# Schedule and PSUM rework of the fused attention and FFN kernel: extra ring banks before the first FFN accumulation, sum of squares moved to GpSimd, weight split and residual add cut into pieces

A Trainium2 kernel in raw Bass, reviewed for correctness before it was run.

## The reference

~~~python
import numpy as np
import jax
import jax.numpy as jnp
def _softmax(x, axis=-1):
    return jax.nn.softmax(x, axis=axis)
def _gelu(x):
    return jax.nn.gelu(x, approximate=True)
def _silu(x):
    return jax.nn.silu(x)
def _sigmoid(x):
    return jax.nn.sigmoid(x)
def _layernorm(x, axis=-1, eps=1e-05):
    m = jnp.mean(x, axis=axis, keepdims=True)
    v = jnp.var(x, axis=axis, keepdims=True)
    return (x - m) / jnp.sqrt(v + eps)
def _scatter_add(tgt, idx, src, axis=0):
    return tgt.at[idx].add(src)
def _segment_sum(src, seg, n):
    return jax.ops.segment_sum(src, seg, n)
kernel_name = 'mk_sandwich_d1_jaxref_r8_631e5f'
def setup_inputs(seed: int=0):
    np.random.seed(seed)
    _w = jnp.asarray
    def _L0_attn_setup():
        import jax, jax.numpy as jnp
        import numpy as np
        B, N, E, HD = (4, 256, 256, 128)
        E2 = 2 * E
        EPS = 1e-06
        key = jax.random.key(seed)
        ks = jax.random.split(key, 7)
        s = 0.02
        return {'x': jax.random.normal(ks[0], (B, N, E), dtype=jnp.float32), 'Wq1': jax.random.normal(ks[1], (E, HD), dtype=jnp.float32) * s, 'Wq2': jax.random.normal(ks[2], (HD, E2), dtype=jnp.float32) * s, 'Wk1': jax.random.normal(ks[3], (E, HD), dtype=jnp.float32) * s, 'Wk2': jax.random.normal(ks[4], (HD, E2), dtype=jnp.float32) * s, 'Wv': jax.random.normal(ks[5], (E, E2), dtype=jnp.float32) * s, 'Wo': jax.random.normal(ks[6], (E2, E), dtype=jnp.float32) * s, 'norm_w': jnp.ones((E2,), dtype=jnp.float32)}
    _L0_attn_in = _L0_attn_setup()
    def _L0_ffn_setup():
        import jax, jax.numpy as jnp
        import numpy as np
        N_BLOCKS = 6
        DIM = 256
        HIDDEN = 4 * DIM
        LN_EPS = 1e-05
        W_SCALE = 0.02
        def _block(x, w1, b1, w2, b2):
            h = jax.nn.gelu(jnp.einsum('bsd,hd->bsh', x, w1) + b1, approximate=False)
            return jnp.einsum('bsh,dh->bsd', h, w2) + b2 + x
        def _layernorm(x, g, b):
            mu = jnp.mean(x, axis=-1, keepdims=True)
            var = jnp.mean(jnp.square(x - mu), axis=-1, keepdims=True)
            return (x - mu) * jax.lax.rsqrt(var + LN_EPS) * g + b
        key = jax.random.key(seed)
        ks = jax.random.split(key, 4)
        x = jax.random.normal(ks[0], (4, 256, DIM), dtype=jnp.float32)
        W1 = jax.random.normal(ks[1], (N_BLOCKS, HIDDEN, DIM), dtype=jnp.float32) * W_SCALE
        B1 = jnp.zeros((N_BLOCKS, HIDDEN), dtype=jnp.float32)
        W2 = jax.random.normal(ks[2], (N_BLOCKS, DIM, HIDDEN), dtype=jnp.float32) * W_SCALE
        B2 = jnp.zeros((N_BLOCKS, DIM), dtype=jnp.float32)
        LN_G = jnp.ones((N_BLOCKS - 1, DIM), dtype=jnp.float32)
        LN_B = jnp.zeros((N_BLOCKS - 1, DIM), dtype=jnp.float32)
        return {'x': x, 'W1': W1, 'B1': B1, 'W2': W2, 'B2': B2, 'LN_G': LN_G, 'LN_B': LN_B}
    _L0_ffn_in = _L0_ffn_setup()
    _d = {'L0_attn_x': _L0_attn_in['x'], 'L0_attn_Wq1': _L0_attn_in['Wq1'], 'L0_attn_Wq2': _L0_attn_in['Wq2'], 'L0_attn_Wk1': _L0_attn_in['Wk1'], 'L0_attn_Wk2': _L0_attn_in['Wk2'], 'L0_attn_Wv': _L0_attn_in['Wv'], 'L0_attn_Wo': _L0_attn_in['Wo'], 'L0_attn_norm_w': _L0_attn_in['norm_w'], 'L0_ffn_W1': _L0_ffn_in['W1'], 'L0_ffn_B1': _L0_ffn_in['B1'], 'L0_ffn_W2': _L0_ffn_in['W2'], 'L0_ffn_B2': _L0_ffn_in['B2'], 'L0_ffn_LN_G': _L0_ffn_in['LN_G'], 'L0_ffn_LN_B': _L0_ffn_in['LN_B']}
    _x0 = _d['L0_attn_x']
    _d['L0_attn_x'] = jax.random.normal(jax.random.fold_in(jax.random.key(seed), 1), (4, 512, 256), dtype=_x0.dtype)
    del _x0
    return _d
def reference(L0_attn_x, L0_attn_Wq1, L0_attn_Wq2, L0_attn_Wk1, L0_attn_Wk2, L0_attn_Wv, L0_attn_Wo, L0_attn_norm_w, L0_ffn_W1, L0_ffn_B1, L0_ffn_W2, L0_ffn_B2, L0_ffn_LN_G, L0_ffn_LN_B):
    def _L0_attn_ref(x, Wq1, Wq2, Wk1, Wk2, Wv, Wo, norm_w):
        import jax, jax.numpy as jnp
        import numpy as np
        B, N, E, HD = (4, 256, 256, 128)
        E2 = 2 * E
        EPS = 1e-06
        q = jax.nn.silu(x @ Wq1 @ Wq2)
        log_f_raw = x @ Wk1 @ Wk2
        v = x @ Wv
        f = jax.nn.sigmoid(log_f_raw)
        log_f = jax.nn.log_sigmoid(f)
        a = jnp.exp(log_f)
        k = 1.0 - a
        def combine(c1, c2):
            a1, b1 = c1
            a2, b2 = c2
            return (a1 * a2, a2 * b1 + b2)
        _, h = jax.lax.associative_scan(combine, (a, k * v), axis=1)
        out = q * h
        out = out * jax.lax.rsqrt(jnp.mean(out * out, axis=-1, keepdims=True) + EPS)
        out = out * norm_w
        return out @ Wo
    def _L0_ffn_ref(x, W1, B1, W2, B2, LN_G, LN_B):
        import jax, jax.numpy as jnp
        import numpy as np
        N_BLOCKS = 6
        DIM = 256
        HIDDEN = 4 * DIM
        LN_EPS = 1e-05
        W_SCALE = 0.02
        def _block(x, w1, b1, w2, b2):
            h = jax.nn.gelu(jnp.einsum('bsd,hd->bsh', x, w1) + b1, approximate=False)
            return jnp.einsum('bsh,dh->bsd', h, w2) + b2 + x
        def _layernorm(x, g, b):
            mu = jnp.mean(x, axis=-1, keepdims=True)
            var = jnp.mean(jnp.square(x - mu), axis=-1, keepdims=True)
            return (x - mu) * jax.lax.rsqrt(var + LN_EPS) * g + b
        for i in range(N_BLOCKS):
            x = _block(x, W1[i], B1[i], W2[i], B2[i])
            if i < N_BLOCKS - 1:
                x = _layernorm(x, LN_G[i], LN_B[i])
        return x
    x = L0_attn_x
    x = x + _layernorm(_L0_attn_ref(_layernorm(x, axis=-1), L0_attn_Wq1, L0_attn_Wq2, L0_attn_Wk1, L0_attn_Wk2, L0_attn_Wv, L0_attn_Wo, L0_attn_norm_w), axis=-1)
    x = x + _layernorm(_L0_ffn_ref(_layernorm(x, axis=-1), L0_ffn_W1, L0_ffn_B1, L0_ffn_W2, L0_ffn_B2, L0_ffn_LN_G, L0_ffn_LN_B), axis=-1)
    return x
_drawn_inputs = setup_inputs
def setup_inputs(seed=0):
    import zlib
    import numpy as np
    out = dict(_drawn_inputs(seed))
    spreads = {'L0_attn_norm_w': (1.0, 0.2),
     'L0_ffn_B1': (0.0, 0.1),
     'L0_ffn_B2': (0.0, 0.1),
     'L0_ffn_LN_G': (1.0, 0.2),
     'L0_ffn_LN_B': (0.0, 0.1)}
    factors = {'L0_attn_Wk1': 6.352, 'L0_attn_Wk2': 6.374}
    for name, (base, spread) in spreads.items():
        noise = np.random.default_rng([zlib.crc32(name.encode()), seed]).standard_normal(out[name].shape)
        drawn = base * np.exp(spread * noise) if base else spread * noise
        out[name] = jnp.asarray(drawn.astype(out[name].dtype))
    for name, factor in factors.items():
        out[name] = (out[name] * factor).astype(out[name].dtype)
    return out
~~~

## The kernel before

This version passed the check below.

~~~python
import numpy as np
import concourse.bass as bass
from concourse import mybir
from contextlib import ExitStack
NT = 4
NB = 6
TOK = 512
LAG = 3
RING = 4
XR = 4
HR = 4
SR = 2
EPS_LN = 1e-5
EPS_RMS = 1e-6
A_AT = [0.0, 26.0, 54.0, 94.0]
A_LONG = [26.0, 28.0, 40.0, 40.0]
F_AT = 58.0
F_MIX = 5.1
F_STEP = 2.62
LASTS = {"sync": 0.1, "scalar": 0.55, "vector": 0.6, "gpsimd": 1.2, "tensor": 1.29,
         "_st": 0.34, "_mv": 0.08, "_nm": 0.33, "_rs": 0.96, "_ve": 0.17, "ri": 0.96, "a": 0.6, "f4": 0.34,
         "ms": 0.07, "pev": 0.4, "turn": 0.86, "zk": 0.65, "zq": 0.65, "rms": 0.5, "q": 2.1 + 2.6,
         "mulg": 0.69, "addb": 0.69, "addb2": 0.69, "x1": 2.3, "wp_hi": 0.95, "wp_lo": 2.3, "wv_lo": 2.3,
         "wo_lo": 2.3, "wo_scaled": 1.9, "fin0": 0.34, "fin1": 0.69}
HOP = 0.2
LAND = 2.1
RATE = 3e5
def arrange(queues, ring_free, slot_free, moved):
    todo = {e: sorted(q, key=lambda o: (o[0], o[1])) for e, q in queues.items()}
    order = {e: [] for e in queues}
    clock = {e: 0.0 for e in queues}
    ends, issued = {}, set()
    banks, bank_of, prior = [None] * RING, {}, {}
    slots, slot_of = [None] * XR, {}
    wire = 0.0
    def lasts(e, done):
        if done is None:
            return LASTS[e] if e != "gpsimd" else 0.69
        return LASTS.get(done[0], LASTS.get(done[0][-3:], LASTS[e]))
    def free(places, freed_by):
        found = None
        for i, who in enumerate(places):
            if who is None:
                at = 0.0
            elif freed_by[who] in ends:
                at = ends[freed_by[who]] + HOP
            else:
                continue
            if found is None or at < found[0]:
                found = (at, i)
        return found
    def start(e, o):
        t = clock[e]
        for w in o[2]:
            if w[0] == "after":
                if w[1] not in issued:
                    return None
            elif w[0] == "ring":
                f = free(banks, ring_free)
                if f is None:
                    return None
                t = max(t, f[0])
                if w[1][0] == "turn" and w[1][1:3] not in slot_of:
                    f = free(slots, slot_free)
                    if f is None:
                        return None
            elif w[0] == "slot":
                if w[1:] not in slot_of:
                    return None
            elif w in ends:
                t = max(t, ends[w] + HOP)
            else:
                return None
        return t
    while any(todo.values()):
        best = None
        for e, q in todo.items():
            pick = None
            for o in (q[:1] if e == "sync" else q[:160]):
                t = start(e, o)
                if t is None:
                    continue
                rank = (max(t, clock[e] + 0.05), o[0], o[1])
                if pick is None or rank < pick[0]:
                    pick = (rank, t, o)
            if pick and (best is None or pick[1] < best[1]):
                best = (e, *pick[1:])
        assert best, [(e, q[0][0], q[0][4]) for e, q in todo.items() if q]
        e, t, o = best
        done = o[4]
        for w in o[2]:
            if w[0] == "ring":
                i = free(banks, ring_free)[1]
                prior["ring", done] = banks[i] and ring_free[banks[i]]
                banks[i] = done
                bank_of[done] = i
                if done[0] == "turn" and done[1:3] not in slot_of:
                    i = free(slots, slot_free)[1]
                    prior["slot", *done[1:3]] = slots[i] and slot_free[slots[i]]
                    slots[i] = done[1:3]
                    slot_of[done[1:3]] = i
        clock[e] = t + (0.1 if done in moved else lasts(e, done))
        if done:
            issued.add(done)
            ends[done] = clock[e]
            if done in moved:
                wire = max(wire, clock[e]) + moved[done] / RATE
                ends[done] = wire + LAND
        todo[e].remove(o)
        order[e].append(o)
    return order, bank_of, slot_of, prior
def f_key(g):
    return F_AT + F_MIX * min(g, 16) + F_STEP * max(g - 16, 0)
def sandwich(nc, x, wq1, wk1, wq2, wk2, wv, wo, nw, w1, b1, w2, b2, lng, lnb, ident_in, out):
    f32 = mybir.dt.float32
    f32r = mybir.dt.float32r
    ALU = mybir.AluOpType
    ACT = mybir.ActivationFunctionType
    ctx = ExitStack()
    with ctx:
        def sb(name, shape, dt=f32):
            return ctx.enter_context(nc.sbuf_tensor(name, shape, dt))
        X = sb("X", [128, NT, 4, 256])
        R = sb("R", [128, NT, 4, 256])
        XH = sb("XH", [128, XR, 2, TOK], f32r)
        XL = sb("XL", [128, XR, 2, TOK], f32r)
        WH = sb("WH", [128, 2, 4096], f32r)
        WL = sb("WL", [128, 2, 4096], f32r)
        STG = sb("STG", [128, SR, 1024])
        HF = sb("HF", [128, 3, TOK])
        HH = sb("HH", [128, HR, TOK], f32r)
        HL = sb("HL", [128, HR, TOK], f32r)
        GB = sb("GB", [128, 2, 3, 256])
        B20 = GB[:, 1, 2, :]
        FB = sb("FB", [128, TOK])
        AB = sb("AB", [128, 2, TOK])
        KB = sb("KB", [128, 2, TOK])
        QB = sb("QB", [128, 4, TOK])
        SB = sb("SB", [128, 4, TOK])
        UH = sb("UH", [128, 2, TOK], f32r)
        UL = sb("UL", [128, 2, TOK], f32r)
        OH = sb("OH", [128, 2, TOK], f32r)
        OL = sb("OL", [128, 2, TOK], f32r)
        B1 = sb("B1", [128, NB * 8])
        NW = sb("NW", [128, 4])
        ID = sb("ID", [128, 128])
        ONE = sb("ONE", [128, 1])
        MH = sb("MH", [128, 4])
        ST = sb("ST", [128, NT, 4, 6])
        MV = sb("MV", [128, NT, 4, 2])
        VE = sb("VE", [128, NT, 4])
        RS = sb("RS", [128, NT, 4])
        MS = sb("MS", [128, NT, 4])
        RI = sb("RI", [128, NT, 4])
        BK = [ctx.enter_context(nc.psum_tensor(f"BK{i}", [128, TOK], f32)) for i in range(8)]
        PA = [BK[4], BK[5]]
        ACC = [[BK[6], BK[7]], [BK[4], BK[5]]]
        queues = {e: [] for e in ("sync", "scalar", "vector", "gpsimd", "tensor")}
        sems, place = {}, {}
        ring_free, slot_free = {}, {}
        bank_of, slot_of, moved = {}, {}, {}
        def op(engine, key, waits, emit, done=None, step=1):
            queues[engine].append((key, len(queues[engine]), waits, emit, done, step))
        def product(key, waits, emit, done, freed):
            ring_free[done] = freed
            op("tensor", key, [*waits, ("ring", done)], lambda e: emit(e, bank_of[done]), done)
        def load(key, dst, src, name, waits=(), engine="sync"):
            moved[name] = 4 * int(np.prod(dst.shape))
            op(engine, key, waits, lambda e: e.dma_start(dst, src), name, 16)
        AW = {"q1": 0, "k1": 256, "q2": 512, "k2": 1024, "v": 1536, "o": 2560}
        raw = {"q1": R[:, 3, 0, :], "k1": R[:, 3, 1, :],
               "q2": R[:, 3, 2:4, :].rearrange("p a n -> p (a n)"),
               "k2": R[:, 2, 0:2, :].rearrange("p a n -> p (a n)"),
               "v": R[:, 1, :, :].rearrange("p a n -> p (a n)"),
               "o": STG[:, 0, :]}
        size = {"q1": 256, "k1": 256, "q2": 512, "k2": 512, "v": 1024, "o": 1024}
        srcs = {"q1": wq1, "k1": wk1, "q2": wq2, "k2": wk2, "v": wv, "o": wo}
        for c in range(4):
            load(-100 + c, X[:, 0, c, :], x[0][:, c, :], (f"ldx0{c}",),
                 engine="sync" if c % 2 == 0 else "scalar")
        for w, key in (("q1", -97), ("k1", -96), ("q2", -93), ("k2", -92), ("v", -91)):
            load(key, raw[w], srcs[w], ("ldw_" + w,), engine="scalar" if w in ("q1", "k1") else "sync")
        load(-95, ID[:, :], ident_in, ("ldid",))
        for t in range(1, NT):
            load(-80 + t, X[:, t, :, :], x[t], (f"ldx{t}",))
        load(-85, NW[:, :], nw, ("ldnw",))
        load(-84, raw["o"], srcs["o"], ("ldw_o",))
        load(-70, B1[:, :], b1, ("ldb1",))
        load(-69, B20, b2[0:1, :].to_broadcast([128, 256]), ("ldb2",))
        op("vector", -100, [], lambda e: e.memset(ONE[:, :], 1.0), ("one",))
        op("gpsimd", -100, [], lambda e: e.memset(MH[:, :], -0.5), ("mhalf",))
        def split(key, src, hi, lo, name, ready, hi_waits=(), lo_waits=(), lo_engine="gpsimd"):
            op("scalar", key, [*ready, *hi_waits],
               lambda e: e.activation(hi, src, ACT.Copy), (name + "_hi",))
            op(lo_engine, key + 0.5, [(name + "_hi",), *ready, *lo_waits],
               lambda e: e.tensor_tensor(lo, src, hi.bitcast(f32), ALU.subtract), (name + "_lo",))
        for w, key in (("q1", -60), ("k1", -59), ("q2", -12.6), ("k2", -12.4), ("v", -12.2)):
            a = AW[w]
            split(key, raw[w], WH[:, 1, a:a + size[w]], WL[:, 1, a:a + size[w]], "w" + w,
                  [("ldw_" + w,)], lo_engine="vector" if w in ("q1", "k1") else "gpsimd")
        op("gpsimd", -2, [("ldw_o",), ("ldnw",)],
           lambda e: e.tensor_tensor(STG[:, 0, :].rearrange("p (m n) -> p m n", m=4),
                                     STG[:, 0, :].rearrange("p (m n) -> p m n", m=4),
                                     NW[:, :].unsqueeze(2).to_broadcast([128, 4, 256]), ALU.mult),
           ("wo_scaled",))
        split(0.5, raw["o"], WH[:, 1, 2560:3584], WL[:, 1, 2560:3584], "wo", [("wo_scaled",)])
        def piece(p):
            b, i = (p - 1) // 4, (p - 1) % 4
            src = (w1 if i < 2 else w2)[b][:, (i % 2) * 1024:(i % 2) * 1024 + 1024]
            return b, i, src, 1024 * i
        for p in range(1, 1 + 4 * NB):
            b, i, src, a = piece(p)
            if b == 0:
                key = 10.0 + 10.0 * i
            else:
                key = f_key(32 * (b - 1)) + 12.0 + 14.0 * i
                if b == 1:
                    key = A_AT[3] + A_LONG[3] + 8.0 + 12.0 * i
            slot = p % SR
            freed = []
            if p >= SR:
                prev = p - SR
                freed = [("wo_lo",)] if prev == 0 else [("wp_lo", prev)]
            load(key - 12 if b else -60 + i, STG[:, slot, :], src, (f"ldp{slot}", p), freed)
            if b == 0:
                free = []
            elif b == 1:
                free = [("proj", NT - 1, 3)]
            else:
                free = [("mm2", 4 * (b - 2) + 3, 7)]
            hi, lo = WH[:, b % 2, a:a + 1024], WL[:, b % 2, a:a + 1024]
            op("scalar", key, [(f"ldp{slot}", p), *free],
               lambda e, hi=hi, slot=slot: e.activation(hi, STG[:, slot, :], ACT.Copy), ("wp_hi", p))
            op("gpsimd", key + 1.5, [("wp_hi", p), (f"ldp{slot}", p), *free],
               lambda e, hi=hi, lo=lo, slot=slot: e.tensor_tensor(lo, STG[:, slot, :],
                                                                  hi.bitcast(f32), ALU.subtract),
               ("wp_lo", p))
        for b in range(NB - 1):
            key = -10.0 if b == 0 else f_key(24) if b == 1 else f_key(32 * (b - 1)) + 20
            free = [("addb2", 4 * b - 1)] if b else []
            for i, v in enumerate((lng[b:b + 1, :], lnb[b:b + 1, :], b2[b + 1:b + 2, :])):
                load(key + 0.01 * i, GB[:, b % 2, i, :], v.to_broadcast([128, 256]), (f"ldg{b % 2}", b, i), free)
        def stats(key, name, t, src, ready, gap=0.0):
            for c in range(4):
                op("vector", key + gap * c, [w for w in ready(c)],
                   lambda e, c=c: e.bn_stats(ST[:, t, c, :], src[:, c, :]), (name + "_st", t, c))
            for c in range(4):
                op("vector", key + gap * 4 + 0.01 * c, [(name + "_st", t, c)],
                   lambda e, c=c: e.bn_aggr(MV[:, t, c, :], ST[:, t, c, :]), (name + "_mv", t, c))
            op("gpsimd", key + gap * 4 + 0.5, [(name + "_mv", t, 3)],
               lambda e: e.tensor_scalar(VE[:, t, :], MV[:, t, :, 1], EPS_LN, 1.0, ALU.add, ALU.mult),
               (name + "_ve", t))
            op("gpsimd", key + gap * 4 + 0.6, [(name + "_ve", t), ("mhalf",)],
               lambda e: e.tensor_tensor(RS[:, t, :], VE[:, t, :], MH[:, :], ALU.pow),
               (name + "_rs", t))
        def norm(key, name, t, dst, src, gap=0.0, extra=()):
            for c in range(4):
                op("vector", key + gap * c, [(name + "_rs", t), *extra],
                   lambda e, c=c: e.tensor_scalar(dst[:, c, :], src[:, c, :], MV[:, t, c, 0:1],
                                                  RS[:, t, c:c + 1], ALU.subtract, ALU.mult),
                   (name + "_nm", t, c))
        def turn(key, name, t, ready, last_use, gap=1.2):
            slot_free[name, t] = last_use
            for k in range(2):
                def tr(e, bank, k=k):
                    for c in range(4):
                        m = e.transpose(bank[:, c * 128:(c + 1) * 128], R[:, t, c, k * 128:(k + 1) * 128], ID[:, :])
                    return m
                ev = ("turn", name, t, k)
                product(key + gap * k, [*ready, ("ldid",)], tr, ev, ("xlo", name, t, k))
                op("scalar", key + gap * k + 0.8, [ev, ("slot", name, t)],
                   lambda e, k=k, ev=ev: e.activation(XH[:, slot_of[name, t], k, :], bank_of[ev][:, :], ACT.Copy),
                   ("xhi", name, t, k))
                op("vector", key + gap * k + 1.5, [("xhi", name, t, k), ("slot", name, t)],
                   lambda e, k=k, ev=ev: e.tensor_tensor(XL[:, slot_of[name, t], k, :], bank_of[ev][:, :],
                                                         XH[:, slot_of[name, t], k, :].bitcast(f32), ALU.subtract),
                   ("xlo", name, t, k))
        def xt(name, t, k):
            return XH[:, slot_of[name, t], k, :], XL[:, slot_of[name, t], k, :]
        def mm3(e, dst, pairs, first=True, last=True, fresh=None):
            todo = []
            for (sh, sl), (mh, ml) in pairs:
                todo += [(sl, mh), (sh, ml), (sh, mh)]
            for i, (s, m) in enumerate(todo):
                r = e.matmul(dst, s, m, start=first and i == 0, stop=last and i == len(todo) - 1)
            return r
        def w_att(name, a, n):
            a += AW[name]
            return WH[:, 1, a:a + n], WL[:, 1, a:a + n]
        for t in range(NT):
            A, LONG = A_AT[t], A_LONG[t]
            x_in = (lambda c: [(f"ldx0{c}",)]) if t == 0 else (lambda c, t=t: [(f"ldx{t}",)])
            stats(A - 16, "l1", t, X[:, t], x_in, 0.5)
            raw_done = {0: [], 1: [("wv_lo",)], 2: [("wk2_lo",)], 3: [("wq1_lo",), ("wk1_lo",), ("wq2_lo",)]}[t]
            norm(A - 11, "l1", t, R[:, t], X[:, t], 0.5, raw_done)
            turn(A - 7.5, "l1", t, [("l1_nm", t, 3)], ("v", t, 3))
            for q in range(2):
                w = ("q1", "k1")[q]
                ev = ("u", t, q)
                def up(e, bank, w=w, t=t):
                    return mm3(e, bank[:, :], [(w_att(w, 128 * k, 128), xt("l1", t, k)) for k in range(2)])
                product(A - 3 + q, [("xlo", "l1", t, 1), (f"w{w}_lo",)], up, ev, ("ulo", t, q))
                ufree = [] if t < 1 else [("zq" if q == 0 else "zk", t - 1, 3)]
                op("scalar", A - 2 + q, [ev, *ufree],
                   lambda e, q=q, ev=ev: e.activation(UH[:, q, :], bank_of[ev][:, :], ACT.Copy), ("uhi", t, q))
                op("vector", A - 1.4 + q, [("uhi", t, q), *ufree],
                   lambda e, q=q, ev=ev: e.tensor_tensor(UL[:, q, :], bank_of[ev][:, :],
                                                         UH[:, q, :].bitcast(f32), ALU.subtract), ("ulo", t, q))
            for m in range(4):
                ev = ("zq", t, m)
                product(A + 0.8 * m, [("ulo", t, 0), ("wq2_lo",)] + ([("after", ("v", t - 1, 3))] if t else []),
                        lambda e, bank, m=m: mm3(e, bank[:, :], [(w_att("q2", 128 * m, 128), (UH[:, 0, :], UL[:, 0, :]))]),
                        ev, ("zc", t, m))
                used = [(n, t - 1, m) for n in ("osq", "ohi", "olo")] if t else []
                op("vector", A + 0.9 + 0.8 * m, [ev, *used],
                   lambda e, m=m, ev=ev: e.tensor_copy(QB[:, m, :], bank_of[ev][:, :]), ("zc", t, m))
            def silu(e):
                for m in range(4):
                    r = e.activation(QB[:, m, :], QB[:, m, :], ACT.Silu)
                return r
            op("scalar", A + 4.5, [("zc", t, m) for m in range(4)], silu, ("q", t))
            for m in range(4):
                M = A + 2.0 + (LONG - 2) / 4 * m
                i = 4 * t + m
                p = i % 2
                def before(name, d=2, i=i):
                    return [(name, (i - d) // 4, (i - d) % 4)] if i >= d else []
                zk, v = ("zk", t, m), ("v", t, m)
                product(M, [("ulo", t, 1), ("wk2_lo",)],
                        lambda e, bank, m=m: mm3(e, bank[:, :], [(w_att("k2", 128 * m, 128), (UH[:, 1, :], UL[:, 1, :]))]),
                        zk, ("t1", t, m))
                product(M + 1.0, [("xlo", "l1", t, 1), ("wv_lo",), ("after", zk)],
                        lambda e, bank, m=m, t=t: mm3(e, bank[:, :], [(w_att("v", 512 * k + 128 * m, 128), xt("l1", t, k))
                                                                      for k in range(2)]),
                        v, ("kv", t, m))
                ab, kb, qb, hb = AB[:, p, :], KB[:, p, :], QB[:, m, :], SB[:, m, :]
                op("scalar", M + 1.0, [zk, *before("t2", 1)],
                   lambda e, zk=zk: e.activation(FB[:, :], bank_of[zk][:, :], ACT.Tanh, scale=0.5), ("t1", t, m))
                op("vector", M + 1.5, [("t1", t, m)],
                   lambda e: e.tensor_scalar(FB[:, :], FB[:, :], 0.25, 0.25, ALU.mult, ALU.add), ("f4", t, m))
                op("scalar", M + 1.7, [("f4", t, m), *before("scan")],
                   lambda e, kb=kb: e.activation(kb, FB[:, :], ACT.Tanh), ("t2", t, m))
                op("gpsimd", M + 2.4, [("t2", t, m), *before("scan")],
                   lambda e, ab=ab, kb=kb: e.tensor_scalar(ab, kb, 0.5, 0.5, ALU.mult, ALU.add), ("a", t, m))
                op("vector", M + 3.3, [v, ("a", t, m)],
                   lambda e, kb=kb, v=v: e.scalar_tensor_tensor(kb, kb, -1.0, bank_of[v][:, :], ALU.add, ALU.mult),
                   ("kv", t, m))
                op("vector", M + 4.8, [("kv", t, m), ("a", t, m)] + ([("rms", t - 1)] if t else []),
                   lambda e, ab=ab, kb=kb, hb=hb: e.tensor_tensor_scan(hb, ab, kb, 0.0, ALU.mult, ALU.add),
                   ("scan", t, m))
                op("gpsimd", M + 6.0, [("scan", t, m), ("q", t)],
                   lambda e, qb=qb, hb=hb: e.tensor_tensor(qb, qb, hb, ALU.mult), ("o", t, m))
                op("scalar", M + 7.4, [("o", t, m), *before("proj")],
                   lambda e, qb=qb, p=p: e.activation(OH[:, p, :], qb, ACT.Copy), ("ohi", t, m))
                op("scalar", M + 8.0, [("o", t, m)],
                   lambda e, qb=qb, hb=hb: e.activation(hb, qb, ACT.Square), ("osq", t, m))
                op("vector", M + 8.1, [("o", t, m), ("ohi", t, m), *before("proj")],
                   lambda e, qb=qb, p=p: e.tensor_tensor(OL[:, p, :], qb, OH[:, p, :].bitcast(f32), ALU.subtract),
                   ("olo", t, m))
                def proj(e, p=p, m=m):
                    wh, wl = w_att("o", 256 * m, 256)
                    for c in range(4):
                        oh, ol = (h[:, p, c * 128:(c + 1) * 128] for h in (OH, OL))
                        dst = PA[c // 2][:, (c % 2) * 256:(c % 2) * 256 + 256]
                        for i, (s, w) in enumerate(((ol, wh), (oh, wl), (oh, wh))):
                            r = e.matmul(dst, s, w, start=(m == 0 and c % 2 == 0 and i == 0),
                                         stop=(m == 3 and i == 2), skip_group_check=True)
                    return r
                op("tensor", M + 8.8, [("olo", t, m), ("ohi", t, m), ("wo_lo",)]
                   + ([("pev", t - 1, 3)] if m == 0 and t else []), proj, ("proj", t, m))
            def rms(e, bank):
                for m in range(4):
                    for c in range(4):
                        r = e.matmul(bank[:, c:c + 1], SB[:, m, c * 128:(c + 1) * 128], ONE[:, :],
                                     start=(m == 0 and c == 0), stop=(m == 3), skip_group_check=True)
                return r
            Z = M + 8.9
            product(Z, [*(("osq", t, m) for m in range(4)), ("one",)], rms, ("rms", t), ("ms", t))
            op("vector", Z + 0.3, [("rms", t)],
               lambda e, t=t: e.tensor_scalar(MS[:, t, :], bank_of["rms", t][:, 0:4], 0.25 / 512, EPS_RMS,
                                              ALU.mult, ALU.add), ("ms", t))
            op("gpsimd", Z + 0.5, [("ms", t), ("mhalf",)],
               lambda e, t=t: e.tensor_tensor(RI[:, t, :], MS[:, t, :], MH[:, :], ALU.pow), ("ri", t))
            for c in range(4):
                op("vector", Z + 1.6 + 0.3 * c, [("ri", t), *(("proj", t, m) for m in range(4)), ("turn", "l1", t, 1)],
                   lambda e, t=t, c=c: e.tensor_scalar(R[:, t, c, :], PA[c // 2][:, (c % 2) * 256:(c % 2) * 256 + 256],
                                                       RI[:, t, c:c + 1], -0.5, ALU.mult, ALU.mult), ("pev", t, c))
            stats(Z + 3, "l2", t, R[:, t], lambda c, t=t: [("pev", t, c)], 0.4)
            norm(Z + 6.5, "l2", t, R[:, t], R[:, t], 0.3)
            op("gpsimd", Z + 8, [("l2_nm", t, 3)],
               lambda e, t=t: e.tensor_tensor(X[:, t, :, :], X[:, t, :, :], R[:, t, :, :], ALU.add), ("x1", t))
            stats(Z + 10.5, "l3", t, X[:, t], lambda c, t=t: [("x1", t)], 0.4)
            norm(Z + 13.5, "l3", t, R[:, t], X[:, t], 0.3)
            turn(Z + 15, "l3", t, [("l3_nm", t, 3)], ("mm1", t, 7))
            for c in range(4):
                op("gpsimd", Z + 17.5 + 0.01 * c, [("turn", "l3", t, 1)],
                   lambda e, t=t, c=c: e.tensor_tensor(R[:, t, c, :], R[:, t, c, :], B20, ALU.add),
                   ("addb2", t) if c == 3 else None)
        for n in range(4 * NB):
            b, t = n // 4, n % 4
            src = "l3" if b == 0 else f"f{b - 1}"
            acc = 0 if n < 2 else (n + 1) % 2
            for j in range(8):
                g = 8 * n + j
                K = f_key(g)
                def at(name, d, g=g):
                    return [(name, (g - d) // 8, (g - d) % 8)] if g >= d else []
                ev = ("mm1", n, j)
                def mm1(e, bank, b=b, t=t, j=j, src=src):
                    return mm3(e, bank[:, :], [((WH[:, b % 2, 1024 * k + 128 * j:1024 * k + 128 * j + 128],
                                                 WL[:, b % 2, 1024 * k + 128 * j:1024 * k + 128 * j + 128]),
                                                xt(src, t, k)) for k in range(2)])
                product(K, [("xlo", src, t, 1), ("wp_lo", 2 + 4 * b)], mm1, ev, ("ghi", n, j))
                hf, hs = g % 3, g % HR
                bias = B1[:, 8 * b + j:8 * b + j + 1]
                op("scalar", K + 1.5, [("mm1", n, j), *at("hlo", 3), ("ldb1",)],
                   lambda e, ev=ev, hf=hf, bias=bias: e.activation(HF[:, hf, :], bank_of[ev][:, :], ACT.Gelu, bias=bias),
                   ("gf", n, j))
                op("scalar", K + 2.2, [("mm1", n, j), *at("mm2", HR)],
                   lambda e, ev=ev, hs=hs, bias=bias: e.activation(HH[:, hs, :], bank_of[ev][:, :], ACT.Gelu, bias=bias),
                   ("ghi", n, j))
                op("vector", K + 2.9, [("gf", n, j), ("ghi", n, j), *at("mm2", HR)],
                   lambda e, hf=hf, hs=hs: e.tensor_tensor(HL[:, hs, :], HF[:, hf, :], HH[:, hs, :].bitcast(f32),
                                                           ALU.subtract), ("hlo", n, j))
                def mm2(e, b=b, n=n, j=j, hs=hs, acc=acc):
                    a = 2048 + 256 * j
                    wh, wl = WH[:, b % 2, a:a + 256], WL[:, b % 2, a:a + 256]
                    for c in range(4):
                        oh, ol = (h[:, hs, c * 128:(c + 1) * 128] for h in (HH, HL))
                        dst = ACC[acc][c // 2][:, (c % 2) * 256:(c % 2) * 256 + 256]
                        for i, (s, w) in enumerate(((ol, wh), (oh, wl), (oh, wh))):
                            r = e.matmul(dst, s, w, start=(j == 0 and c % 2 == 0 and i == 0),
                                         stop=(j == 7 and i == 2), skip_group_check=True)
                    return r
                free = []
                if j == 0:
                    free = ([] if n == 0 else [("y", 0, 1)] if n == 1 else
                            [("pev", NT - 1, 3)] if n == 2 else [("y", 1, 1)] if n == 3 else [("y", n - 2, 1)])
                op("tensor", f_key(g + LAG) + 1.3, [("hlo", n, j), ("ghi", n, j), ("wp_lo", 4 + 4 * b), *free],
                   mm2, ("mm2", n, j))
            E = f_key(8 * n + 7 + LAG) + 3.0
            for h in range(2):
                op("vector", E + 0.7 * h, [("mm2", n, 7), ("addb2", n)],
                   lambda e, n=n, t=t, h=h, acc=acc: e.tensor_tensor(
                       R[:, t, 2 * h:2 * h + 2, :].rearrange("p a n -> p (a n)"), ACC[acc][h][:, :],
                       R[:, t, 2 * h:2 * h + 2, :].rearrange("p a n -> p (a n)"), ALU.add), ("y", n, h))
            name = f"f{b}"
            sp = 1.0 if b < NB - 1 else 0.3
            stats(E + 1.5 * sp, name, t, R[:, t], lambda c, n=n: [("y", n, c // 2)], 1.3 * sp)
            norm(E + 9 * sp, name, t, R[:, t], R[:, t], 1.3 * sp)
            if b < NB - 1:
                for i, (nm, o) in enumerate((("mulg", ALU.mult), ("addb", ALU.add))):
                    for c in range(4):
                        wait = ([("ldg%d" % (b % 2), b, 2), (name + "_nm", t, c)] if i == 0 else [("mulg", n, c)])
                        op("gpsimd", E + 14 + 3 * i + 0.5 * c, wait,
                           lambda e, t=t, c=c, b=b, i=i, o=o: e.tensor_tensor(R[:, t, c, :], R[:, t, c, :],
                                                                              GB[:, b % 2, i, :], o), (nm, n, c))
                turn(E + 20, name, t, [("addb", n, 3)], ("mm1", n + 4, 7), 2.6)
                for c in range(4):
                    op("gpsimd", E + 24 + 0.5 * c, [("turn", name, t, 1)],
                       lambda e, t=t, c=c, b=b: e.tensor_tensor(R[:, t, c, :], R[:, t, c, :],
                                                                GB[:, b % 2, 2, :], ALU.add),
                       ("addb2", n + 4) if c == 3 else None)
            else:
                for c in range(4):
                    eng = "gpsimd" if c % 2 else "vector"
                    op(eng, E + 5 + 0.01 * c, [(name + "_nm", t, c)],
                       lambda e, t=t, c=c: e.tensor_tensor(R[:, t, c, :], R[:, t, c, :], X[:, t, c, :], ALU.add),
                       (f"fin{c % 2}", t, c))
                    load(E + 6 + 0.01 * c, out[t][:, c, :], R[:, t, c, :], ("stored", t, c), [(f"fin{c % 2}", t, c)])
        op("sync", 1e9, [("stored", NT - 1, 3)], lambda e: None)
        order, banks, slots, prior = arrange(queues, ring_free, slot_free, moved)
        bank_of.update((d, BK[i]) for d, i in banks.items())
        slot_of.update(slots)
        owner = {}
        for e, q in order.items():
            for key, _, waits, emit, done, step in q:
                if done is None:
                    continue
                s = done[0]
                if s not in sems:
                    sems[s] = [ctx.enter_context(nc.semaphore("s_" + s)), 0]
                    owner[s] = e
                assert owner[s] == e, s
                sems[s][1] += step
                place[done] = sems[s][1]
        def resolve(w):
            return prior[w] if w[0] in ("ring", "slot") else None if w[0] == "after" else w
        def issue(eng, name):
            seen = {}
            for key, _, waits, emit, done, step in order[name]:
                for w in waits:
                    w = resolve(w)
                    if w is None:
                        continue
                    s, v = w[0], place[w]
                    if seen.get(s, 0) < v:
                        seen[s] = v
                        eng.wait_ge(sems[s][0], v)
                last = emit(eng)
                if done is not None:
                    last.then_inc(sems[done[0]][0], step)
        block = ctx.enter_context(nc.Block())
        @block.sync
        def _(eng):
            issue(eng, "sync")
        @block.scalar
        def _(eng):
            issue(eng, "scalar")
        @block.vector
        def _(eng):
            issue(eng, "vector")
        @block.gpsimd
        def _(eng):
            issue(eng, "gpsimd")
        @block.tensor
        def _(eng):
            issue(eng, "tensor")
def kernel(**inputs):
    import concourse.bacc as bacc
    from concourse.bass_utils import run_bass_kernel_spmd
    a = {k[3:]: np.asarray(v) for k, v in inputs.items()}
    feat = {
        "x": a["attn_x"].reshape(4, 4, 128, 256).transpose(0, 2, 1, 3),
        "wq1": a["attn_Wq1"].reshape(2, 128, 128).transpose(1, 0, 2).reshape(128, 256),
        "wk1": a["attn_Wk1"].reshape(2, 128, 128).transpose(1, 0, 2).reshape(128, 256),
        "wq2": a["attn_Wq2"],
        "wk2": a["attn_Wk2"],
        "wv": a["attn_Wv"].reshape(2, 128, 512).transpose(1, 0, 2).reshape(128, 1024),
        "wo": a["attn_Wo"].reshape(4, 128, 256).transpose(1, 0, 2).reshape(128, 1024),
        "nw": a["attn_norm_w"].reshape(4, 128).T,
        "w1": a["ffn_W1"].transpose(0, 2, 1).reshape(6, 2, 128, 1024).transpose(0, 2, 1, 3).reshape(6, 128, 2048),
        "b1": a["ffn_B1"].reshape(6, 8, 128).transpose(2, 0, 1).reshape(128, 48),
        "w2": a["ffn_W2"].transpose(0, 2, 1).reshape(6, 8, 128, 256).transpose(0, 2, 1, 3).reshape(6, 128, 2048),
        "b2": a["ffn_B2"],
        "lng": a["ffn_LN_G"],
        "lnb": a["ffn_LN_B"],
        "ident": np.eye(128, dtype=np.float32),
    }
    nc = bacc.Bacc("TRN2", target_bir_lowering=False, num_devices=1)
    arrays, args = {}, []
    for name, v in feat.items():
        v = np.ascontiguousarray(v)
        arrays[f"in_{name}"] = v
        args.append(nc.dram_tensor(f"in_{name}", v.shape, mybir.dt.from_np(v.dtype), kind="ExternalInput").ap())
    out = nc.dram_tensor("out_0", (4, 128, 4, 256), mybir.dt.float32, kind="ExternalOutput").ap()
    sandwich(nc, *args, out)
    r = run_bass_kernel_spmd(nc, [arrays], core_ids=[0])
    got = np.asarray(r.results[0]["out_0"])
    return got.transpose(0, 2, 1, 3).reshape(4, 512, 256)
~~~

## The change

The change shortens the attention phase and the start of the FFN. Two PSUM banks that the first FFN accumulator does not need yet join the product ring until `mm2(0,0)` claims them, and the projection moves to banks 6 and 7. GpSimd adds the four squared tiles, so the RMS product needs four matmuls instead of sixteen. The low-part weight subtraction runs in halves and the residual add runs per 128-token chunk, so dependents start sooner and long GpSimd operations block less.

~~~diff
--- before.py
+++ after.py
@@ -6,22 +6,24 @@
 NB = 6
 TOK = 512
 LAG = 3
 RING = 4
+EARLY = 2
 XR = 4
 HR = 4
 SR = 2
 EPS_LN = 1e-5
 EPS_RMS = 1e-6
 A_AT = [0.0, 26.0, 54.0, 94.0]
 A_LONG = [26.0, 28.0, 40.0, 40.0]
 F_AT = 58.0
+W_AT = 14.0
 F_MIX = 5.1
 F_STEP = 2.62
 LASTS = {"sync": 0.1, "scalar": 0.55, "vector": 0.6, "gpsimd": 1.2, "tensor": 1.29,
          "_st": 0.34, "_mv": 0.08, "_nm": 0.33, "_rs": 0.96, "_ve": 0.17, "ri": 0.96, "a": 0.6, "f4": 0.34,
-         "ms": 0.07, "pev": 0.4, "turn": 0.86, "zk": 0.65, "zq": 0.65, "rms": 0.5, "q": 2.1 + 2.6,
-         "mulg": 0.69, "addb": 0.69, "addb2": 0.69, "x1": 2.3, "wp_hi": 0.95, "wp_lo": 2.3, "wv_lo": 2.3,
+         "ms": 0.07, "pev": 0.4, "turn": 0.86, "zk": 0.65, "zq": 0.65, "rms": 0.8, "q": 2.1 + 2.6,
+         "mulg": 0.69, "addb": 0.69, "addb2": 0.69, "x1": 0.69, "wp_hi": 0.95, "wp_lo": 1.2, "wv_lo": 2.3,
          "wo_lo": 2.3, "wo_scaled": 1.9, "fin0": 0.34, "fin1": 0.69}
 HOP = 0.2
 LAND = 2.1
 RATE = 3e5
@@ -29,18 +31,21 @@
     todo = {e: sorted(q, key=lambda o: (o[0], o[1])) for e, q in queues.items()}
     order = {e: [] for e in queues}
     clock = {e: 0.0 for e in queues}
     ends, issued = {}, set()
-    banks, bank_of, prior = [None] * RING, {}, {}
+    banks, bank_of, prior = [None] * (RING + EARLY), {}, {}
+    shut = set()
     slots, slot_of = [None] * XR, {}
     wire = 0.0
     def lasts(e, done):
         if done is None:
             return LASTS[e] if e != "gpsimd" else 0.69
         return LASTS.get(done[0], LASTS.get(done[0][-3:], LASTS[e]))
-    def free(places, freed_by):
+    def free(places, freed_by, but=()):
         found = None
         for i, who in enumerate(places):
+            if i in but:
+                continue
             if who is None:
                 at = 0.0
             elif freed_by[who] in ends:
                 at = ends[freed_by[who]] + HOP
@@ -55,9 +60,9 @@
             if w[0] == "after":
                 if w[1] not in issued:
                     return None
             elif w[0] == "ring":
-                f = free(banks, ring_free)
+                f = free(banks, ring_free, shut)
                 if f is None:
                     return None
                 t = max(t, f[0])
                 if w[1][0] == "turn" and w[1][1:3] not in slot_of:
@@ -66,8 +71,13 @@
                         return None
             elif w[0] == "slot":
                 if w[1:] not in slot_of:
                     return None
+            elif w[0] == "claim":
+                f = free(banks[w[1]:w[1] + 1], ring_free)
+                if f is None:
+                    return None
+                t = max(t, f[0])
             elif w in ends:
                 t = max(t, ends[w] + HOP)
             else:
                 return None
@@ -89,17 +99,20 @@
         e, t, o = best
         done = o[4]
         for w in o[2]:
             if w[0] == "ring":
-                i = free(banks, ring_free)[1]
+                i = free(banks, ring_free, shut)[1]
                 prior["ring", done] = banks[i] and ring_free[banks[i]]
                 banks[i] = done
                 bank_of[done] = i
                 if done[0] == "turn" and done[1:3] not in slot_of:
                     i = free(slots, slot_free)[1]
                     prior["slot", *done[1:3]] = slots[i] and slot_free[slots[i]]
                     slots[i] = done[1:3]
                     slot_of[done[1:3]] = i
+            elif w[0] == "claim":
+                prior[w] = banks[w[1]] and ring_free[banks[w[1]]]
+                shut.add(w[1])
         clock[e] = t + (0.1 if done in moved else lasts(e, done))
         if done:
             issued.add(done)
             ends[done] = clock[e]
@@ -152,10 +165,10 @@
         RS = sb("RS", [128, NT, 4])
         MS = sb("MS", [128, NT, 4])
         RI = sb("RI", [128, NT, 4])
         BK = [ctx.enter_context(nc.psum_tensor(f"BK{i}", [128, TOK], f32)) for i in range(8)]
-        PA = [BK[4], BK[5]]
-        ACC = [[BK[6], BK[7]], [BK[4], BK[5]]]
+        PA = [BK[6], BK[7]]
+        ACC = [[BK[4], BK[5]], [BK[6], BK[7]]]
         queues = {e: [] for e in ("sync", "scalar", "vector", "gpsimd", "tensor")}
         sems, place = {}, {}
         ring_free, slot_free = {}, {}
         bank_of, slot_of, moved = {}, {}, {}
@@ -210,18 +223,18 @@
             return b, i, src, 1024 * i
         for p in range(1, 1 + 4 * NB):
             b, i, src, a = piece(p)
             if b == 0:
-                key = 10.0 + 10.0 * i
+                key = W_AT + 9.0 * i
             else:
                 key = f_key(32 * (b - 1)) + 12.0 + 14.0 * i
                 if b == 1:
                     key = A_AT[3] + A_LONG[3] + 8.0 + 12.0 * i
             slot = p % SR
             freed = []
             if p >= SR:
                 prev = p - SR
-                freed = [("wo_lo",)] if prev == 0 else [("wp_lo", prev)]
+                freed = [("wo_lo",)] if prev == 0 else [("wp_lo", prev, 0), ("wp_lo", prev, 1)]
             load(key - 12 if b else -60 + i, STG[:, slot, :], src, (f"ldp{slot}", p), freed)
             if b == 0:
                 free = []
             elif b == 1:
@@ -230,12 +243,14 @@
                 free = [("mm2", 4 * (b - 2) + 3, 7)]
             hi, lo = WH[:, b % 2, a:a + 1024], WL[:, b % 2, a:a + 1024]
             op("scalar", key, [(f"ldp{slot}", p), *free],
                lambda e, hi=hi, slot=slot: e.activation(hi, STG[:, slot, :], ACT.Copy), ("wp_hi", p))
-            op("gpsimd", key + 1.5, [("wp_hi", p), (f"ldp{slot}", p), *free],
-               lambda e, hi=hi, lo=lo, slot=slot: e.tensor_tensor(lo, STG[:, slot, :],
-                                                                  hi.bitcast(f32), ALU.subtract),
-               ("wp_lo", p))
+            for h in range(2):
+                part = slice(512 * h, 512 * h + 512)
+                op("gpsimd", key + 1.5 + 2 * h, [("wp_hi", p), (f"ldp{slot}", p), *free],
+                   lambda e, hi=hi, lo=lo, slot=slot, part=part: e.tensor_tensor(
+                       lo[:, part], STG[:, slot, part], hi[:, part].bitcast(f32), ALU.subtract),
+                   ("wp_lo", p, h))
         for b in range(NB - 1):
             key = -10.0 if b == 0 else f_key(24) if b == 1 else f_key(32 * (b - 1)) + 20
             free = [("addb2", 4 * b - 1)] if b else []
             for i, v in enumerate((lng[b:b + 1, :], lnb[b:b + 1, :], b2[b + 1:b + 2, :])):
@@ -366,17 +381,20 @@
                             r = e.matmul(dst, s, w, start=(m == 0 and c % 2 == 0 and i == 0),
                                          stop=(m == 3 and i == 2), skip_group_check=True)
                     return r
                 op("tensor", M + 8.8, [("olo", t, m), ("ohi", t, m), ("wo_lo",)]
-                   + ([("pev", t - 1, 3)] if m == 0 and t else []), proj, ("proj", t, m))
+                   + ([("after", ("proj", t, m - 1))] if m else [("pev", t - 1, 3)] if t else []), proj, ("proj", t, m))
+            for m in range(1, 4):
+                op("gpsimd", A + 2.0 + (LONG - 2) / 4 * m + 8.6,
+                   [("osq", t, m), ("osq", t, 0) if m == 1 else ("ssum", t, m - 1)],
+                   lambda e, m=m: e.tensor_tensor(SB[:, 0, :], SB[:, 0, :], SB[:, m, :], ALU.add), ("ssum", t, m))
             def rms(e, bank):
-                for m in range(4):
-                    for c in range(4):
-                        r = e.matmul(bank[:, c:c + 1], SB[:, m, c * 128:(c + 1) * 128], ONE[:, :],
-                                     start=(m == 0 and c == 0), stop=(m == 3), skip_group_check=True)
+                for c in range(4):
+                    r = e.matmul(bank[:, c:c + 1], SB[:, 0, c * 128:(c + 1) * 128], ONE[:, :],
+                                 start=(c == 0), stop=True, skip_group_check=True)
                 return r
-            Z = M + 8.9
-            product(Z, [*(("osq", t, m) for m in range(4)), ("one",)], rms, ("rms", t), ("ms", t))
+            Z = M + 9.5
+            product(Z, [("ssum", t, 3), ("one",)], rms, ("rms", t), ("ms", t))
             op("vector", Z + 0.3, [("rms", t)],
                lambda e, t=t: e.tensor_scalar(MS[:, t, :], bank_of["rms", t][:, 0:4], 0.25 / 512, EPS_RMS,
                                               ALU.mult, ALU.add), ("ms", t))
             op("gpsimd", Z + 0.5, [("ms", t), ("mhalf",)],
@@ -386,11 +404,13 @@
                    lambda e, t=t, c=c: e.tensor_scalar(R[:, t, c, :], PA[c // 2][:, (c % 2) * 256:(c % 2) * 256 + 256],
                                                        RI[:, t, c:c + 1], -0.5, ALU.mult, ALU.mult), ("pev", t, c))
             stats(Z + 3, "l2", t, R[:, t], lambda c, t=t: [("pev", t, c)], 0.4)
             norm(Z + 6.5, "l2", t, R[:, t], R[:, t], 0.3)
-            op("gpsimd", Z + 8, [("l2_nm", t, 3)],
-               lambda e, t=t: e.tensor_tensor(X[:, t, :, :], X[:, t, :, :], R[:, t, :, :], ALU.add), ("x1", t))
-            stats(Z + 10.5, "l3", t, X[:, t], lambda c, t=t: [("x1", t)], 0.4)
+            for c in range(4):
+                op("gpsimd", Z + 7.5 + 0.6 * c, [("l2_nm", t, c)],
+                   lambda e, t=t, c=c: e.tensor_tensor(X[:, t, c, :], X[:, t, c, :], R[:, t, c, :], ALU.add),
+                   ("x1", t, c))
+            stats(Z + 9, "l3", t, X[:, t], lambda c, t=t: [("x1", t, c)], 0.4)
             norm(Z + 13.5, "l3", t, R[:, t], X[:, t], 0.3)
             turn(Z + 15, "l3", t, [("l3_nm", t, 3)], ("mm1", t, 7))
             for c in range(4):
                 op("gpsimd", Z + 17.5 + 0.01 * c, [("turn", "l3", t, 1)],
@@ -409,9 +429,9 @@
                 def mm1(e, bank, b=b, t=t, j=j, src=src):
                     return mm3(e, bank[:, :], [((WH[:, b % 2, 1024 * k + 128 * j:1024 * k + 128 * j + 128],
                                                  WL[:, b % 2, 1024 * k + 128 * j:1024 * k + 128 * j + 128]),
                                                 xt(src, t, k)) for k in range(2)])
-                product(K, [("xlo", src, t, 1), ("wp_lo", 2 + 4 * b)], mm1, ev, ("ghi", n, j))
+                product(K, [("xlo", src, t, 1), *(("wp_lo", 1 + 4 * b + i, h) for i in range(2) for h in range(2))], mm1, ev, ("ghi", n, j))
                 hf, hs = g % 3, g % HR
                 bias = B1[:, 8 * b + j:8 * b + j + 1]
                 op("scalar", K + 1.5, [("mm1", n, j), *at("hlo", 3), ("ldb1",)],
                    lambda e, ev=ev, hf=hf, bias=bias: e.activation(HF[:, hf, :], bank_of[ev][:, :], ACT.Gelu, bias=bias),
@@ -431,13 +451,13 @@
                         for i, (s, w) in enumerate(((ol, wh), (oh, wl), (oh, wh))):
                             r = e.matmul(dst, s, w, start=(j == 0 and c % 2 == 0 and i == 0),
                                          stop=(j == 7 and i == 2), skip_group_check=True)
                     return r
-                free = []
+                free = [("after", ("mm2", n, j - 1))]
                 if j == 0:
-                    free = ([] if n == 0 else [("y", 0, 1)] if n == 1 else
+                    free = ([("claim", RING + i) for i in range(EARLY)] if n == 0 else [("y", 0, 1)] if n == 1 else
                             [("pev", NT - 1, 3)] if n == 2 else [("y", 1, 1)] if n == 3 else [("y", n - 2, 1)])
-                op("tensor", f_key(g + LAG) + 1.3, [("hlo", n, j), ("ghi", n, j), ("wp_lo", 4 + 4 * b), *free],
+                op("tensor", f_key(g + LAG) + 1.3, [("hlo", n, j), ("ghi", n, j), *(("wp_lo", 3 + 4 * b + i, h) for i in range(2) for h in range(2)), *free],
                    mm2, ("mm2", n, j))
             E = f_key(8 * n + 7 + LAG) + 3.0
             for h in range(2):
                 op("vector", E + 0.7 * h, [("mm2", n, 7), ("addb2", n)],
@@ -484,9 +504,9 @@
                 assert owner[s] == e, s
                 sems[s][1] += step
                 place[done] = sems[s][1]
         def resolve(w):
-            return prior[w] if w[0] in ("ring", "slot") else None if w[0] == "after" else w
+            return prior[w] if w[0] in ("ring", "slot", "claim") else None if w[0] == "after" else w
         def issue(eng, name):
             seen = {}
             for key, _, waits, emit, done, step in order[name]:
                 for w in waits:
~~~

## The check

The check is the build for the chip, then a run in the instruction-level simulator with its race detector on. The run must end, and the outputs must be finite and agree with the reference within bounds. The ways it can end:

A. it passes
B. a data race: two accesses to the same memory (SBUF, PSUM or DRAM) that nothing orders, a PSUM bank conflict among them
C. a semaphore race: a wait that different increments can meet, or an increment or clear that is not ordered with a wait and can change what the wait sees
D. deadlock or hang: instructions wait on each other for ever, whether the build finds the cycle, the simulator stops, or the run times out
E. NaN or inf turns up in an output or on the way
F. wrong values: finite, but they differ from the reference by more than the check allows
G. a read of memory that was never written or still holds another tile's data, or an access out of bounds
H. the build refuses the kernel: no space, an operand or instruction that the hardware rules do not allow, or a check of the builder such as low-precision accumulation
I. the chip stops the program with an error

## The review, before the run

**Banks 4 and 5 (riskiest).** They are ring banks until `("claim", RING + i)` on `mm2(0,0)`, then `ACC[0]`.
- The claim stores `prior[w] = banks[w[1]] and ring_free[banks[w[1]]]`. `resolve` now includes "claim", so PE waits for the last reader of each bank. `shut` keeps later products out.
- `mm2(1,0)` waits `("y", 0, 1)`. n=2 uses banks 6/7, the old `PA`, and waits `("pev", NT - 1, 3)`. n=3 waits `("y", 1, 1)`. Both bank pairs are covered.

**Can the claim fail to happen?** `mm1(0,4)` may take bank 4 or 5. It is freed by `ghi(4)`, which waits `mm2(0,0)`, which would then wait on that same bank.
- `mm2(0,0)` has key 58 + 3·5.1 + 1.3 = 74.6, against 78.4 for `mm1(0,4)`, so it wins when both can start.
- Start time ranks first, though. After `mm1(0)` ends, `mm2(0,0)` has its data about 2.3 later, and PE reaches `mm1(4)` about 3.9 later.
- If bank 4 or 5 then holds `mm1(3)` or a tile-2 `v`/`zk`, `mm1(4)` can go first. If it also lands in the other of the pair, `arrange` stops at `assert best`.
- Nothing structural excludes this; only the modelled times do. It is the least trusted place. If `arrange` finishes, its order satisfies every wait and cannot hang at run time.

**Ring and `rms`.** `scan(t+1)` waits `rms(t)`, which needs a ring bank and is now later by the `ssum` chain. `v(t+1,2)`, `zk(t+1,3)` and `v(t+1,3)` hold banks until `rms(t)`. Six banks instead of four offset the delay until the claim, and `rms(t)` has a lower key than the next tile's stuck products.

**`mm1` bank freed by `ghi`, also read by `gf`.** This is safe while `gf` precedes `ghi` on ScalarE. `gf(3)` waits `hlo(0)` and `ghi(3)` does not, so a late `hlo(0)` could swap them. About four scalar operations of slack make this unlikely. The hazard is old.

**SB and `ssum`.**
- `ssum(t,1)` waits `osq(t,0)` and `osq(t,1)`; later ones wait `("ssum", t, m - 1)` by semaphore.
- `rms` waits `ssum(t,3)`, and `scan(t+1,m)` waits `rms(t)`. No SB slice is overwritten early.

**RMS matmuls.** `start=(c == 0)` clears the bits for the whole bank on all four quadrants. Columns 1 to 3 then overwrite, as the Trainium skill's PSUM page describes. The old m=0 pass relied on the same rule. `ms` reads only columns 0:4.

**Accumulation order.** `("after", ("proj", t, m - 1))` and `("after", ("mm2", n, j - 1))` keep the start matmul first on the in-order PE. Every `after` target is on the same engine.

**`wp_lo` halves.**
- There are 48 increments, all from GpSimd.
- `mm1` waits both halves of pieces 1+4b and 2+4b, and `mm2` those of 3+4b and 4+4b.
- STG reload waits both halves of `p - SR`. The slices cover 0:512 and 512:1024.

**`x1` per chunk.**
- `x1(t,c)` waits `l2_nm(t,c)`, and `l3_st(t,c)` waits `x1(t,c)`. Ready times rise with c, so `l3_mv(t,3)` stays last.
- `l3_mv(t,c)` rewrites only MV chunk c, after `l2_nm(t,c)` read it; `l2_ve` finished earlier.
- `l3_rs` rewrites RS only after `l2_nm(t,3)`. `l3_nm` overwrites R after every `x1`.

**Semaphores.** There is one new name, `ssum`. Each name keeps one owner engine under `assert owner[s] == e`, and waits resolve to cumulative counts in issue order.

**Numerics.** The sum of squares is still fp32 with the unchanged 0.25/512 scale. No tensor is read before it is written.

The arrangement is deterministic, and the retuned constants (`W_AT`, `LASTS`) suggest it was run to completion.

A 0.69, B 0.07, C 0.02, D 0.14, E 0.01, F 0.03, G 0.01, H 0.02, I 0.01

Forecast: A

## The result

The version passed the check.

## Which parts matter

Each of these was run through the same check:

- the change without its part at lines 234 to 392 (from `op("gpsimd", key + 1.5, [("wp_hi", p), (f"ldp{slot}", p), *free],`) of the kernel before: was refused by the build ("AssertionError: [('sync', -58, ('ldp1', 3)), ('scalar', 32.0, ('wp_hi', 3)), ('vector', 60.9, ('hlo', 0, 0)), ('gpsimd', 33.5, ('wp_lo', 3)), ('tensor', 58.0, ('mm1', 0, 0))] /   line 560, in kernel: sandwich(nc, *args, out) /   line 485, in sandwich: order, banks, slots, prior = arrange(queues, ring_free, slot_free, moved)")

## Why

The version passed the build, the run and the race detector. The riskiest change is the loan of banks 4 and 5 to the product ring.

**The claim.** A product in the ring records in `ring_free[done]` the reader that frees its bank. For `mm1` that is `ghi`; `gf` reads the same bank and is covered by being placed ahead of `ghi` on ScalarE, which no wait forces. When `mm2(0,0)` is placed, `prior[w] = banks[w[1]] and ring_free[banks[w[1]]]` saves the reader of each lent bank. `shut.add(w[1])` keeps later products out, and `free(banks, ring_free, shut)` honours it. `resolve` turns "claim" into a real semaphore wait, so PE starts the accumulation after that reader is done. Without `shut`, a later product could overwrite a live accumulator. Without "claim" in `resolve`, `place[w]` would have no such key. Neither was run.

**Could the claim wait for ever?** In code order `mm1(0,4)` comes before its own `ghi`, and `ghi(0,4)` carries `*at("mm2", HR)`, which is `mm2(0,0)`. If `arrange` placed `mm1(0,4)` in bank 4 or 5 first, `mm2(0,0)` would wait for `ghi(0,4)`, and `ghi(0,4)` for `mm2(0,0)`. No line forbids that placement; it is left to modelled times. The build got past `assert best`, so the placement did not arise with these constants. A finished arrangement is also free of deadlock: each semaphore wait names an event that had already ended in the modelled order.

**The accumulators.** `PA` and `ACC` swap banks together. Accumulators n=0 and n=1 use banks 4/5, and n=2 uses 6/7 after `("pev", NT - 1, 3)`. From n=1 on, each other reuse of a pair waits for `y`. `("after", ("mm2", n, j - 1))` matters because only j=0 carries the claim. Without it a ready `mm2(0,1)` could be placed first, write a bank still in the ring, and then be overwritten by the starting matmul. That was not run. "after" adds no semaphore, which is enough because both products run on PE in program order.

**The sum of squares.** `ssum(t,1)` waits for both squares, later sums wait for the one before, and `rms` waits for `ssum(t,3)`. `scan(t+1,m)` waits for `rms(t)`, so no SB slice is overwritten early. `start=(c == 0)` clears the whole bank's bits and the other columns then overwrite. The Trainium skill's PSUM page states that rule, and the old m=0 pass used it too.

**The split weights.** The event names must change on both sides. The run without the part at lines 234 to 392 shows this. There the GpSimd operation again signals `("wp_lo", p)`, while the reload and the matmuls still wait for `("wp_lo", prev, 0)` and its like. Piece 3 is the first with a previous piece: slot 1, prev 1. Its load waits for an event that no operation signals. The tool message fits: sync stands at `('ldp1', 3)`, scalar and GpSimd at piece 3, and tensor at `('mm1', 0, 0)`, which waits for the halves of pieces 1 and 2. This is a missing producer, not a cycle.

**The chunked residual.** `x1(t,c)` waits for `l2_nm(t,c)`, and the l3 statistics wait per chunk. `l3_nm` rewrites R only after `l3_rs`, hence after `l3_mv(t,3)` and `x1(t,3)`. This relies on the chunks being placed in order, which their keys and ready times favour.

**Not settled.** The left-out part also held the `proj` ordering, `ssum`, the smaller `rms` and the chunked `x1`. The run failed on event names first, so it says nothing about those separately. The placement that `arrange` chose is not printed, so the margin of the claim is unknown. No time was shown.

## On a chip

The pass does not show by how much the outputs stay within the bounds; the Trainium skill's ScalarE page calls the chip's activation tables, used here for `Gelu`, `Silu` and `Tanh`, piecewise cubics with a per-function error budget. Whether the new order is faster is shown by nothing here; the durations in `LASTS` are a model from which `arrange` picks the order, the banks and the slots.

## The review in hindsight

The forecast was right. The deciding steps were the claim ("PE waits for the last reader of each bank. `shut` keeps later products out") and "If `arrange` finishes, its order satisfies every wait and cannot hang at run time". Together they reduced the worst risk to a question the build itself answers. The review also saw that no line excludes the bad placement of `mm1(0,4)` and kept a share for D.

Its check that both halves of `wp_lo` are signalled and waited for concerns the point at which the left-out run fails.

Two steps were weaker. "Six banks instead of four offset the delay" was not counted. "The retuned constants (`W_AT`, `LASTS`) suggest it was run to completion" is a guess about history, not a property of the code. On accumulation order it rightly said that the `after` waits keep the start matmul first; it did not add that they also carry the bank waits, since only j=0 has the claim (or, for later n, the wait for `y` or `pev`).

## What to carry to other kernels

When one operation is split and its completion event renamed, search for every wait on the old name and on the new one: in the run with the producer left unsplit, the build stopped on a load waiting for an event nobody signals. When a buffer is lent to a pool and later taken back, check three things: the taker waits for every reader of the lent buffer, the pool stops handing the buffer out, and no later user of the buffer can be placed ahead of the taker. Where a build-time scheduler places the work, a cycle that only modelled times avoid should be reviewed again whenever those times change.
